# A change to a kernel

A Trainium2 kernel in raw Bass. Each change is traced through the code before it is run; then its result is given, and at the end why.

## The inputs

From the reference program:

~~~python
kernel_name = 'mk_conv_preact_d2_conv_nhwc256_9af07e'
~~~

The reference program's inputs, by name, type and shape:

~~~text
x: float32 [16, 112, 112, 256]
L0_conv_kernel: float32 [3, 3, 256, 1]
L1_conv_ca_w1: float32 [16, 256]
L1_conv_ca_w2: float32 [256, 16]
L1_conv_lsa_w: float32 [7, 7, 2, 1]
L1_conv_A: float32 [1, 16]
L1_conv_d_w: float32 [1, 1]
L1_conv_d_b: float32 [1]
L1_conv_B_w: float32 [16, 1]
L1_conv_B_b: float32 [16]
L1_conv_C_w: float32 [16, 1]
L1_conv_C_b: float32 [16]
L1_conv_bn_gamma: float32 [256]
L1_conv_bn_beta: float32 [256]
~~~

## The kernel

This version passes the check below. Parts that the changes do not touch are left out, as marked.

~~~python
import concourse.bass as bass
from concourse import mybir
from contextlib import ExitStack
def binary_conv_then_gated_ssm_block(
    nc: bass.Bass,
    x_d: bass.AP,
    conv_k_d: bass.AP,
    w1_d: bass.AP,
    w2_d: bass.AP,
    lsa_d: bass.AP,
    A_d: bass.AP,
    d_w_d: bass.AP,
# ... lines 13 to 20 left out
):
# ... lines 22 to 29 left out
    P = 128
    NB, H, W, C = x_d.shape
    HW = H * W
    NJ = C // P
    GS = C // 32
    RS = 16
    NS = H // RS
    SP = RS * W
    NT = SP // P
    TG = NT // 2
    TP = TG * P
    RT = TP // W
# ... lines 42 to 45 left out
    PACK = 1024.0
    HALF = (PACK + 1) / 2
    ROUND = 1.5 * 2 ** 23 * PACK
    KS, PAD = 7, 3
    NST = A_d.shape[1]
    NRED = w1_d.shape[2]
    GI = min(P // NST, NB)
    NGRP = NB // GI
    NPQ = HW // P
    TC = 896
    YW = TC // 4
# ... lines 57 to 62 left out
    ssm_d = nc.dram_tensor("ssm_scratch", (NGRP, 3, GI, HW), fp32, kind="Internal").ap()
    y_d = nc.dram_tensor("y_scratch", (NGRP, HW // YW, 32, YW), fp32, kind="Internal").ap()
    bands_d = nc.dram_tensor("bands_scratch", (H, KS * 2 * H), fp32, kind="Internal").ap()
    gate_d = nc.dram_tensor("gate_scratch", (NB, HW // (SP // 4), 3, SP // 4), bf16, kind="Internal").ap()
    ctx = ExitStack()
    with ctx:
# ... lines 69 to 72 left out
        def sem(name):
            return ctx.enter_context(nc.semaphore(name))
# ... lines 75 to 80 left out
        xc = [sb(f"xc{b}", [P, NJ, SP]) for b in range(2)]
# ... lines 82 to 89 left out
        hsum = sb("hsum", [P, SP])
# ... lines 91 to 94 left out
        scratch = sb("scratch", [P, 4 * TP], fp16)
# ... lines 96 to 131 left out
        par = sb("par", [P, NB, 2 * NJ])
# ... lines 133 to 138 left out
        bank = [psum[:, b * 1024:(b + 1) * 1024] for b in range(4)]
        turn = bank[0:2]
# ... lines 141 to 147 left out
        NU = H2 // RT
# ... lines 149 to 165 left out
        class Steps:
            def __init__(self, eng, done, base):
                self.eng, self.done, self.base, self.n = eng, done, base, 0
            def __call__(self, ins):
                ins.then_inc(self.done, 1)
                self.n += 1
                self.eng.wait_ge(self.done, self.base + self.n)
# ... lines 173 to 207 left out
        stored = [[sem(f"stored{u}_{j}") for j in range(NJ)] for u in range(NU)]
# ... lines 209 to 243 left out
        def ring(i, c):
# ... lines 245 to 247 left out
        def tile(n):
            u, part, j = (n // 4 - 1) % NU, n // 2 % 2, n % 2
# ... lines 250 to 260 left out
        first_ring = (tile_ps, turn[0], turn[1])
        def turns(b, ring, n):
            return (n + ring - 1 - b) // ring
        KP = P // GI
        NQ = HW // KP
        R = GI * NST
        KR = 2 * GI
# ... lines 268 to 273 stand in the diff
        BR = BW // W
        assert BR * W == BW
        FP = NB * WQ
        NF = KS * 2 * H
        xcf = [xc[k][:, :, :].rearrange("p j n -> p (j n)") for k in range(2)]
        spare = last_unit[:, :, :, :].rearrange("p j a n -> p (j a n)")
        after_signs = signs_raw[:, :].bitcast(fp32)
        GR = NS * BW // 2
        bands_flat = stage[0:H, 0:NF]
        bands = bands_flat.rearrange("p (d k h) -> p d k h", d=KS, k=2)
        fpad = [stage[0:H, NF + k * FP:NF + (k + 1) * FP].rearrange("p (b w) -> p b w", w=WQ) for k in range(2)]
        assert NF + 2 * FP <= 3 * SP
        low_fp = NF + FP + FP // 2
        assert low_fp + NQ <= NF + 2 * FP and 4 * NQ <= 4 * TP and 5 * NQ <= 4 * SP
        px = [[spare[:, k * NQ:(k + 1) * NQ] for k in range(4)] + [stage[:, low_fp:low_fp + NQ]],
              [xcf[0][:, k * NQ:(k + 1) * NQ] for k in range(4)] + [xcf[1][:, 0:NQ]]]
        assert NGRP == 2 and 4 * NQ <= 2 * SP
        hs = [after_signs[0:R, GR + k * TC:GR + (k + 1) * TC] for k in range(2)]
        decay = [after_signs[0:R, GR + (2 + k) * TC:GR + (3 + k) * TC] for k in range(ND)]
        WS = GR + (2 + ND) * TC
        w_dx, w_y = after_signs[:, WS:WS + KW], after_signs[:, WS + KW:WS + KW + 32]
# ... lines 295 to 305 stand in the diff
        NCG = NC // NGRP
        feat_in = sem("feat_in")
        s_raw = sem("s_raw")
        pads_made = sem("pads_made")
        conv_in = sem("conv_in")
        bands_in = sem("bands_in")
        weights_made = sem("weights_made")
        sel_turned = sem("sel_turned")
        sel_made = sem("sel_made")
# ... lines 315 to 329 stand in the diff
        s_made = sem("s_made")
        s_sig = sem("s_sig")
        split_made = sem("split_made")
        gates_out = sem("gates_out")
# ... lines 334 to 340 stand in the diff
            return bank[n % 2][:, 512:512 + YW] if n < NCG else bank[3][:, n % 2 * 512:n % 2 * 512 + YW]
        def halves_of(w):
            return [(q, min(q + 512, w)) for q in range(0, w, 512)]
        def small_ps(i):
            return tile_ps if i < NB - 1 else turn[1]
        def store_px(sp, g, k, t):
            sp.dma_start(ssm_d[g, k, :, :].rearrange("i (k n) -> (i k) n", k=KP), t).then_inc(ssm_out[g], 16)
        def load_m(sp, g, t):
            sp.dma_start(t, feat_d[0, g * GI:(g + 1) * GI, :].rearrange("b (k n) -> (b k) n", k=KP)).then_inc(feat_in, 16)
        def load_features(sp, g):
# ... lines 351 to 372 stand in the diff
            q = c0 // YW
            sp.dma_start(y_d[g, q:q + 4, :, :].rearrange("q r n -> (q r) n"), yrow[n % 2]).then_inc(y_out[n % 2], 16)
        def delta_step(dve, g, k):
# ... lines 376 to 385 left out
            if k == 0:
                ins = nc.vector.tensor_scalar(z, m, dcol[:, 0:1], dcol[:, 1:2], ALU.mult, ALU.add)
            elif k == 1:
                ins = nc.vector.scalar_tensor_tensor(e, z, -1.0, z, ALU.mult, ALU.min)
            elif k == 2:
                ins = nc.vector.tensor_scalar(u, e, 1.0, None, ALU.add)
            elif k == 3:
                ins = nc.vector.scalar_tensor_tensor(e, u, -1.0, e, ALU.add, ALU.subtract)
            elif k == 4:
                ins = nc.vector.tensor_tensor(l, l, e, ALU.subtract)
            elif k == 5:
                ins = nc.vector.scalar_tensor_tensor(l, z, 0.0, l, ALU.max, ALU.add)
            elif k == 6:
                ins = nc.vector.tensor_tensor(u, l, m, ALU.mult)
            else:
                ins = nc.vector.tensor_tensor(e, u, m, ALU.mult)
            ins.then_inc(delta_steps, 1)
        def delta_exp(act, g):
            act.wait_ge(delta_steps, 8 * g + 2)
            nc.scalar.activation(px[g][2], px[g][2], ACT.Exp).then_inc(delta_act, 1)
# ... lines 406 to 408 left out
        def scan(dve, n):
            k, g, c0, w = chunks[n]
            dve.wait_ge(decay_made, n + 1)
            dve.wait_ge(dx_made, n + 1)
            if n >= 2:
# ... lines 414 to 426 stand in the diff
            if n >= 2:
                act.wait_ge(y_out[n % 2], 16 * (n // 2))
# ... lines 429 to 436 stand in the diff
                pe.wait_ge(scanned, n - 1)
# ... lines 438 to 444 stand in the diff
            if n >= 2:
                pe.wait_ge(y_evac, n - 1)
            for q in range(4):
                last = nc.tensor.matmul(y_ps(n)[32 * q:32 * (q + 1), :], w_y,
                                        hs[n % 2][:, q * YW:(q + 1) * YW], start=True, stop=True)
            last.then_inc(y_made, 1)
        def convolve(g, b, k):
            dw, f = divmod(k, 2)
            i0 = g * GI + b * IB
# ... lines 454 to 457 left out
        with nc.Block() as block:
            @block.sync
            def _(sp):
# ... lines 461 to 468 left out
                def load_g(i, c):
# ... lines 470 to 476 left out
                    sp.dma_start(xg[ring(i, c)], x1_d[i, :, :, c * TP:(c + 1) * TP].rearrange("j c n -> c j n")
                                 ).then_inc(g_in[ring(i, c)], 16)
# ... lines 479 to 494 left out
                sp.dma_start(lsa[:, :], lsa_d.broadcast_to([H, KS * KS * 2])).then_inc(lsa_in, 16)
# ... lines 496 to 504 left out
                sp.wait_ge(band_steps, KS * 2 * KS)
# ... lines 506 to 610 left out
            def _(act):
# ... lines 612 to 651 left out
                def apply_gate(i, c, resident=False):
# ... lines 653 to 663 left out
                    if not halved(i, c):
                        src = xt[:, 1, c * TP:(c + 1) * TP] if resident else xg[b][:, 1, :]
                        ins = nc.scalar.activation(xg[b][:, 1, :], src, ACT.Identity,
                                                   bias=gbias[:, i % 2, 1:2], scale=cur[i % 2][:, 1, 1:2])
                    ins.then_inc(gated, 1)
                def max_rows(i):
                    act.wait_ge(rows_turned, i + 1)
                    act.wait_ge(feats_out, i * 16 + 1)
                    nc.scalar.activation(pmax_rows[:, :], rows_ps, ACT.Identity).then_inc(rows_made, 1)
                def average(i, c):
                    s, b = c // 2, c // 2 % 2
                    act.wait_ge(summed, i * NP + c + 1)
                    if c % 2 == 0:
                        act.wait_ge(sum_out[b], i * (16 * turns(b, 2, NS)) + 16 * (s // 2) + 1)
                    nc.scalar.activation(srow[b][:, c % 2, :], sum_ps(c), ACT.Identity).then_inc(averaged, 1)
                for n in range(NTILE):
                    evacuate(0, n)
                def image(i):
                    first, more, channels = i == 0, i + 1 < NB, i >= 1
# ... lines 683 to 710 left out
                    square(i, NU - 1, 0, first)
                    square(i, NU - 1, 1, first)
                    if more and channels:
                        average(i - 1, 9)
# ... lines 715 to 724 stand in the diff
                gate_exp(NB - 1)
                apply_gate(NB - 2, 12)
                average(NB - 2, 10)
                apply_gate(NB - 2, 13)
                average(NB - 2, 11)
# ... lines 730 to 735 stand in the diff
                apply_gate(NB - 1, 1, True)
                average(NB - 2, 13)
                max_rows(NB - 2)
                for c in range(2, NP + 2):
                    if c < NP:
                        apply_gate(NB - 1, c, True)
                    if c - 1 < NCG:
                        make_decay(act, c - 1)
# ... lines 744 to 747 left out
            def _(dve):
# ... lines 749 to 763 left out
                for part in range(2):
                    for u in range(NS):
                        nc.vector.tensor_reduce(coef[:, :, part, u], kval[:, :, :], AX, ALU.add).then_inc(coef_steps, 1)
# ... lines 767 to 781 left out
                for dh in range(KS):
                    for m in range(2 * KS):
# ... lines 784 to 788 left out
                        else:
                            dve.wait_ge(band_steps, n - 2 * KS + 1)
# ... lines 791 to 793 left out
                        ins.then_inc(band_steps, 1)
# ... lines 795 to 1039 left out
            def _(pe):
                pe.wait_ge(consts_made, 14)
                def turn_tile(i, n):
# ... lines 1043 to 1045 left out
                    if j == 0:
                        pe.wait_ge(x_in[b], i * (16 * turns(b, 3, NP)) + 16 * (k // 3 + 1))
# ... lines 1048 to 1059 left out
                    ring = turned_ps(n) if i else first_ring[n % 3]
                    for t in range(TG):
                        ins = nc.tensor.transpose(ring[:, t * P:(t + 1) * P],
                                                  xin[b][:, t, j * P:(j + 1) * P], ident[:, :])
                    ins.then_inc(turned, 1)
# ... lines 1065 to 1067 left out
                def stat_sums(i):
                    pe.wait_ge(sums_made, i + 1)
                    nc.tensor.matmul(small_ps(i)[:, 1000:1000 + 2 * NJ], groups[:, :], st[:, 0:2, :].rearrange("p a j -> p (a j)"),
                                     start=True, stop=True).then_inc(st_made, 1)
                def hidden(i):
                    pe.wait_ge(fc_in_made, i + 1)
                    for j in range(NJ):
                        ins = nc.tensor.matmul(small_ps(i)[0:NRED, 960:962], w1[:, j, :], fc_in[:, j, :], start=j == 0, stop=j == NJ - 1)
                    ins.then_inc(hid_made, 1)
                def gate(i):
                    pe.wait_ge(hid_in, i + 1)
                    for j in range(NJ):
                        ins = nc.tensor.matmul(small_ps(i)[:, 980 + j:981 + j], w2[:, j * P:(j + 1) * P], hid[:, :],
                                               start=True, stop=True)
                    ins.then_inc(gate_made, 1)
                def channel_sums(i, c):
# ... lines 1084 to 1086 left out
                    for j in range(NJ):
                        for q in range(4):
                            ins = nc.tensor.matmul(sum_ps(c)[32 * q:32 * (q + 1), :], over_c[:, :],
                                                   xg[ring(i, c)][:, j, q * SQ:(q + 1) * SQ],
                                                   start=j == 0, stop=j == NJ - 1)
                    ins.then_inc(summed, 1)
                def blocks_back(i, c):
                    pe.wait_ge(maxed, i * NP + c + 1)
                    for q in range(2):
# ... lines 1096 to 1099 left out
                        for t in range(4 * q, min(4 * q + 4, TG)):
                            ins = nc.tensor.transpose(max_ps[q][:, (t - 4 * q) * P:(t - 4 * q + 1) * P],
                                                      xm[c % 2][:, t * P:(t + 1) * P],
                                                      ident[:, :])
                        ins.then_inc(max_turned, 1)
                for n in range(NTILE):
                    turn_tile(0, n)
                group_sums(0)
                pe.wait_ge(taps_made, 4 + 9 * NJ)
                def max_rows(i):
# ... lines 1110 to 1122 stand in the diff
                            last.then_inc(s_made, 1)
                def channels_late(i, c):
                    pe.wait_ge(averaged, i * NP + c - 1)
                    channel_sums(i, c)
                    blocks_back(i, c)
                def image(i):
                    first, more, channels = i == 0, i + 1 < NB, i >= 1
                    for h in range(NP):
# ... lines 1131 to 1142 left out
                        if u == 0:
# ... lines 1144 to 1149 left out
                            for t in range(9):
# ... lines 1151 to 1154 left out
                                ins = tap(1, t)
                        else:
                            for t in range(9):
# ... lines 1158 to 1164 left out
                                ins = tap(1, t)
                        ins.then_inc(convolved, 1)
# ... lines 1167 to 1176 left out
                    def turn_next(n):
                        if more:
# ... lines 1179 to 1181 left out
                    if more:
                        if channels:
                            blocks_back(i - 1, 9)
                            pe.wait_ge(evacuated, (i + 2) * NTILE)
# ... lines 1186 to 1205 stand in the diff
                for c in range(NP):
                    channels_late(NB - 1, c)
                    if c + 1 < NCG:
                        spread(pe, c + 1)
                    read_out(pe, c)
                max_rows(NB - 1)
        NN = 2 * NS
        NIT = NB // 2
        assert NB % 2 == 0
        slots = [xt[:, :, s * SP:(s + 1) * SP] for s in range(NS)]
        BW = SP // 4
        gate_rows = signs_raw[0:12, 0:NS * BW].bitcast(bf16)
        def load_gate(sp, arrived, place, s):
            sp.dma_start(gate_rows[:, s * BW:(s + 1) * BW],
                         gate_d[place, s * 4:(s + 1) * 4, :, :].rearrange("k q n -> (k q) n")
                         ).then_inc(arrived[s], 16)
# ... lines 1222 to 1225 left out
        def broadcast_gate(dst, s):
            for b in range(4):
                last = nc.tensor.matmul(dst[:, b, :], picked[:, b * P:(b + 1) * P],
                                        gate_rows[:, s * BW:(s + 1) * BW], start=True, stop=True)
            return last
        def fours(t):
            return t.rearrange("p (b n) -> p b n", b=4)
        curs = sb("curs", [P, 2, 2 * NJ])
        G0 = (3 * GW + 1) // 2
        g1_p = scratch[:, :].bitcast(fp32)[:, G0:G0 + NB * NS * NJ].rearrange("p (n j o) -> p n j o", n=2 * NS, j=NJ)
        g2_p = scratch[:, :].bitcast(fp32)[:, G0 + NB * NS * NJ:G0 + 2 * NB * NS * NJ].rearrange("p (n j o) -> p n j o", n=2 * NS, j=NJ)
        wsum = sb("wsum", [P, NB, 2 * NJ])
        bn = sb("bn", [P, 12, NJ])
        arrived3 = [sem(f"arrived3_{s}") for s in range(NS)]
        spread3 = sem("spread3")
# ... lines 1241 to 1246 stand in the diff
        bn_ln = sem("bn_ln")
        bn_exp = sem("bn_exp")
        gate_ps3 = [banks(psum[:, b * 2048:(b + 1) * 2048], BW) for b in range(2)]
        U3, Q3 = 3, 4
# ... lines 1251 to 1305 stand in the diff
                            sp.wait_ge(u_made3, it * (2 * NN) + 2 * (n + 1) + U3)
                            load_slot(sp, arrived3, it * 2 + n // NS, it * 2 + n // NS + 1, n % NS)
                step(0, True)
                if NIT > 2:
# ... lines 1310 to 1333 stand in the diff
                        for j in range(NJ):
                            act.wait_ge(u_made3, it * (2 * NN) + 2 * n + j + 1 + U3)
                            u = xc[n % 2][:, j, :]
                            nc.scalar.activation(u, u, ACT.Square,
                                                 accum_out=g2_p[:, n, j, bass.ds(it, 1)]).then_inc(squared3, 1)
                squares3(0)
                with act.Fori(1, NIT) as it:
                    squares3(it)
                act.wait_ge(bn_var, 1)
                nc.scalar.activation(bn[:, 4, :], bn[:, 3, :], ACT.Ln).then_inc(bn_ln, 1)
                act.wait_ge(bn_ln, 1)
                nc.scalar.activation(bn[:, 5, :], bn[:, 4, :], ACT.Exp, scale=-0.5).then_inc(bn_exp, 1)
            @block.vector
            def _(dve):
# ... lines 1348 to 1381 stand in the diff
                        h, s = divmod(n, NS)
                        if s == 0:
# ... lines 1384 to 1389 stand in the diff
                            nc.vector.scalar_tensor_tensor(
                                fours(xc[n % 2][:, j, :]), fours(slots[s][:, j, :]), curs[:, h, j:j + 1],
                                gate_ps3[n % 2], ALU.add, ALU.mult,
                                accum_out=g1_p[:, n, j, bass.ds(it, 1)]).then_inc(u_made3, 1)
# ... lines 1394 to 1399 stand in the diff
                    for h in range(2):
                        nc.vector.tensor_reduce(bnsum[:, h:NB:2, k * NJ:(k + 1) * NJ],
                                                t[:, h * NS:(h + 1) * NS, :, :].rearrange("p s j o -> p o j s"),
                                                AX, ALU.add).then_inc(reduced3, 1)
                steps = Steps(dve, bn_steps, 0)
                dve.wait_ge(reduced3, 4)
                count = 1.0 / (NB * HW)
                scales = par[:, :, NJ:2 * NJ]
# ... lines 1408 to 1417 left out
                dve.sem_inc(bn_var, 1)
# ... lines 1419 to 1426 left out
                steps(nc.vector.tensor_tensor(shift, betas[:, :], t, ALU.subtract))
                for j in range(NJ):
                    steps(nc.vector.tensor_scalar(par[:, :, NJ + j], par[:, :, NJ + j], scale[:, j:j + 1],
# ... lines 1430 to 1445 stand in the diff
                    for n in range(NN):
# ... lines 1447 to 1452 stand in the diff
        cur_made4 = sem("cur_made4")
        u_made4 = sem("u_made4")
        relu_made = sem("relu_made")
        x2_made = sem("x2_made")
# ... lines 1457 to 1461 left out
        E4, W4, X4 = 3, 1, 2
        def place(it, h):
            return (2 * it + h - 1) % NB if isinstance(it, int) else it * 2 + h - 1
        def image_at(it, h):
            return (2 * it + h - 2) % NB if isinstance(it, int) else it * 2 + h - 2
        with nc.Block() as block:
            @block.sync
            def _(sp):
                for s in range(NS):
                    sp.sem_inc(arrived4[s], 32)
                def step(it, more):
                    for n in range(NN):
                        h, s = divmod(n, NS)
                        sp.wait_ge(staged, it * (NN * TG) + (n + 1) * TG + E4)
                        sp.dma_start(out_strips[image_at(it, h), s * SP:(s + 1) * SP, :].rearrange("(p t) c -> p t c", t=NT),
                                     outs[n % 2][:, :, :]).then_inc(written[n % 2], 16)
                        if n < NS or more:
                            load_slot(sp, arrived4, image_at(it, h + 1), place(it, h + 1), s)
                step(0, True)
                if NIT > 2:
                    with sp.Fori(1, NIT - 1) as it:
                        step(it, True)
                step(NIT - 1, False)
                for b in range(2):
# ... lines 1486 to 1497 stand in the diff
                        if n + 2 < NN or more:
                            spread(it, n + 2)
                        pe.wait_ge(x2_made, it * (2 * NN) + 2 * (n + 1) + X4)
                        for k in range(TG):
                            if k != 3:
                                pe.wait_ge(staged, it * (NN * TG) + n * TG + (k if k > 3 else k + 1))
                            for v in range(2):
                                for j in range(NJ):
                                    block_in = slots[n % NS][:, j, :].rearrange("c (p t) -> c t p", t=NT)[:, 2 * k + v, :]
                                    last = nc.tensor.transpose(
                                        out_ps[k % 4][:, v * C + j * P:v * C + (j + 1) * P], block_in, ident[:, :])
                            last.then_inc(turned4, 1)
                step(0, True)
                if NIT > 2:
                    with pe.Fori(1, NIT - 1) as it:
                        step(it, True)
                step(NIT - 1, False)
            @block.scalar
            def _(act):
                act.sem_inc(staged, E4)
                for b in range(2):
                    act.sem_inc(written[b], W4)
                def relu(it, n):
                    h = n // NS % 2
                    for j in range(NJ):
                        act.wait_ge(u_made4, it * (2 * NN) + 2 * n + j + 1)
                        u = xc[n % 2][:, j, :]
                        nc.scalar.activation(u, u, ACT.Relu, bias=bn[:, 7, j:j + 1],
                                             scale=curs[:, h, NJ + j:NJ + j + 1]).then_inc(relu_made, 1)
                relu(0, 0)
                def step(it, more):
                    for n in range(NN):
                        if n + 1 < NN or more:
                            relu(it, n + 1)
                        act.wait_ge(written[n % 2], it * (16 * NS) + 16 * (n // 2) + W4)
                        for k in range(TG):
                            act.wait_ge(turned4, it * (NN * TG) + n * TG + k + 1)
                            nc.scalar.activation(outs[n % 2][:, 2 * k:2 * k + 2, :].rearrange("p t c -> p (t c)"),
                                                 out_ps[k % 4], ACT.Identity).then_inc(staged, 1)
                step(0, True)
                if NIT > 2:
                    with act.Fori(1, NIT - 1) as it:
                        step(it, True)
# ... lines 1541 to 1570 stand in the diff
                        step(it, True)
                step(NIT - 1, False)
def kernel(**inputs):
# ... lines 1574 to 1577 left out
    C = a["x"].shape[3]
# ... lines 1579 to 1603 left out
~~~

## The check

Each version is built for the chip and then run in the instruction-level simulator with its race detector on. The run must end, and the outputs must be finite and agree with the reference within bounds. A version can fail by a data race, a semaphore race, a deadlock, NaN or inf, wrong values, a read of memory that it has not written, or a refusal by the build. The simulator fills memory that was never written with NaN and refuses most reads of bytes that still belong to an earlier tile.

## Change 1, to the kernel above

~~~diff
--- before.py
+++ after.py
@@ -268,6 +268,7 @@
         RQ = 32
         KW = RQ + KR
         ND, NROW = 3, 2
+        ND1, NROW1 = 4, 4
         WQ = W + KS - 1
         GW = GI * W
         BW = SP // 4
@@ -295,11 +296,41 @@
         sel_dx = after_signs[0:KW, WS + KW + 32:WS + KW + 32 + R]
         assert 2 * (WS + KW + 32 + R) <= NJ * HP * WP
         rows = [spare[:, k * TC:(k + 1) * TC] for k in range(NROW)]
+        rows1 = [xcf[0][:, k * TC:(k + 1) * TC] for k in range(NROW1)]
+        decay1 = [xcf[1][0:R, k * TC:(k + 1) * TC] for k in range(ND1)]
         yrow = [spare[:, NROW * TC + k * YW:NROW * TC + (k + 1) * YW] for k in range(2)]
         assert NROW * TC + 2 * YW <= 4 * TP
         s_out = [hsum[0:H, k * GW:(k + 1) * GW] for k in range(2)]
+        s_map = hsum[0:H, 0:GW]
+        assert 2 * GW <= SP
         y_in = [stage[0:H, 3 * SP + k * GW:3 * SP + (k + 1) * GW] for k in range(2)]
-        split = scratch[0:H, :].bitcast(bf16)[:, 0:3 * GW].rearrange("p (k n) -> p k n", k=3)
+        split = [t[0:H, :].bitcast(bf16)[:, 0:3 * GW].rearrange("p (k n) -> p k n", k=3)
+                 for t in (spare[:, NROW * TC + 2 * YW:NROW * TC + 2 * YW + 3 * GW // 2], scratch[:, :])]
+        assert NROW * TC + 2 * YW + 3 * GW // 2 <= 4 * TP
+        NA = 64 // (TC // W)
+        last_out = [sem(f"last_out{q}") for q in range(3)]
+        def part_rows(part):
+            return (0, 64) if part == 0 else (64, H)
+        def strips_of(part):
+            r0, r1 = part_rows(part)
+            return range(r0 // RS, r1 // RS)
+        def store_last(eng, part, q):
+            r0, r1 = part_rows(part)
+            for a in range(BR):
+                eng.dma_start(gate_d[0, r0 // BR:r1 // BR, q, a * W:(a + 1) * W],
+                              split[1][r0 + a:r1:BR, q, (GI - 1) * W:GI * W]).then_inc(last_out[q], 16)
+        def load_y(eng, k, q, part=None):
+            r0, r1 = (0, H) if part is None else part_rows(part)
+            done = k * NCG + r1 // (TC // W)
+            for b in range(2):
+                eng.wait_ge(y_out[b], 16 * turns(b, 2, done))
+            if k >= 1:
+                eng.wait_ge(split_made, 1)
+            ya = YW // W
+            for a in range(ya):
+                eng.dma_start(y_in[q][r0 + a:r1:ya, :].rearrange("h (b w) -> h b w", w=W),
+                              y_d[k, r0 // ya:r1 // ya, q * GI:(q + 1) * GI, a * W:(a + 1) * W]
+                              ).then_inc(y_back[q], 16)
         order = list(range(NGRP))
         chunks = [(k, g, c0, min(TC, HW - c0)) for k, g in enumerate(order) for c0 in range(0, HW, TC)]
         NC = len(chunks)
@@ -315,15 +346,15 @@
         delta_steps = sem("delta_steps")
         delta_act = sem("delta_act")
         ssm_out = [sem(f"ssm_out{g}") for g in range(NGRP)]
-        rows_in = [sem(f"rows_in{b}") for b in range(NROW)]
-        spread_in = [sem(f"spread_in{b}") for b in range(ND)]
+        rows_in = [sem(f"rows_in{b}") for b in range(NROW + NROW1)]
+        spread_in = [sem(f"spread_in{b}") for b in range(ND + ND1)]
         dx_made = sem("dx_made")
         decay_made = sem("decay_made")
         scanned = sem("scanned")
         y_made = sem("y_made")
         y_evac = sem("y_evac")
         y_out = [sem(f"y_out{b}") for b in range(2)]
-        y_back = sem("y_back")
+        y_back = [sem(f"y_back{q}") for q in range(2)]
         y_steps = sem("y_steps")
         y_sum = sem("y_sum")
         y_sig = sem("y_sig")
@@ -334,7 +365,7 @@
         IB = max(1, 512 // W)
         assert GI == 2 * IB
         s_ps = [bank[2][0:H, b * 512:b * 512 + IB * W] for b in range(2)]
-        sel_ps = bank[2]
+        sel_ps = turn[0][:, 768:768 + P]
         def dx_ps(n):
             return bank[2] if n < NCG else bank[n % 2]
         def y_ps(n):
@@ -351,22 +382,34 @@
             for k in range(2):
                 sp.dma_start(fpad[k][:, g * GI:(g + 1) * GI, PAD:PAD + W],
                              feat_d[k, g * GI:(g + 1) * GI, :].rearrange("b (h w) -> h b w", w=W)).then_inc(conv_in, 16)
+        def rows_of(n):
+            if n < NCG:
+                return rows[n % NROW], rows_in[n % NROW], n // NROW + 1
+            b = (n - NCG) % NROW1
+            return rows1[b], rows_in[NROW + b], (n - NCG) // NROW1 + 1
+        def decay_of(n):
+            if n < NCG:
+                return decay[n % ND], spread_in[n % ND], n // ND + 1
+            b = (n - NCG) % ND1
+            return decay1[b], spread_in[ND + b], (n - NCG) // ND1 + 1
         def load_rows(sp, n):
             k, g, c0, w = chunks[n]
-            b = n % NROW
-            if n >= NROW:
-                sp.wait_ge(dx_made, n - NROW + 1)
+            ring = NROW1 if k else NROW
+            if n - k * NCG >= ring:
+                sp.wait_ge(dx_made, n - ring + 1)
+            place, done, _ = rows_of(n)
             for q, (q0, q1) in enumerate(halves_of(w)):
-                sp.dma_start(rows[b][q * RQ:q * RQ + KR, 0:q1 - q0],
-                             ssm_d[g, 0:2, :, c0 + q0:c0 + q1].rearrange("k i t -> (k i) t")).then_inc(rows_in[b], 16)
+                sp.dma_start(place[q * RQ:q * RQ + KR, 0:q1 - q0],
+                             ssm_d[g, 0:2, :, c0 + q0:c0 + q1].rearrange("k i t -> (k i) t")).then_inc(done, 16)
         def load_spread(sp, n):
             k, g, c0, w = chunks[n]
-            b = n % ND
-            if n >= ND:
-                sp.wait_ge(scanned, n - ND + 1)
-            sp.dma_start(decay[b][:, 0:w],
+            ring = ND1 if k else ND
+            if n - k * NCG >= ring:
+                sp.wait_ge(scanned, n - ring + 1)
+            place, done, _ = decay_of(n)
+            sp.dma_start(place[:, 0:w],
                          ssm_d[g, 2, :, c0:c0 + w].rearrange("i (o t) -> o i t", o=1).broadcast_to(
-                             [NST, GI, w])).then_inc(spread_in[b], 16)
+                             [NST, GI, w])).then_inc(done, 16)
         def store_y(sp, n):
             k, g, c0, w = chunks[n]
             sp.wait_ge(y_evac, n + 1)
@@ -414,13 +457,14 @@
                 dve.wait_ge(y_made, n - 1)
             if n >= 1:
                 dve.wait_ge(scanned, n)
-            nc.vector.tensor_tensor_scan(hs[n % 2][:, 0:w], decay[n % ND][:, 0:w], dx_ps(n)[0:R, 0:w],
+            nc.vector.tensor_tensor_scan(hs[n % 2][:, 0:w], decay_of(n)[0][:, 0:w], dx_ps(n)[0:R, 0:w],
                                          0.0 if c0 == 0 else hs[(n - 1) % 2][:, TC - 1:TC],
                                          ALU.mult, ALU.add).then_inc(scanned, 1)
         def make_decay(act, n):
             w = chunks[n][3]
-            act.wait_ge(spread_in[n % ND], 16 * (n // ND + 1))
-            nc.scalar.activation(decay[n % ND][:, 0:w], decay[n % ND][:, 0:w], ACT.Exp,
+            place, done, times = decay_of(n)
+            act.wait_ge(done, 16 * times)
+            nc.scalar.activation(place[:, 0:w], place[:, 0:w], ACT.Exp,
                                  scale=scol[0:R, 0:1]).then_inc(decay_made, 1)
         def evac_y(act, n):
             act.wait_ge(y_made, n + 1)
@@ -429,8 +473,8 @@
             nc.scalar.activation(yrow[n % 2], y_ps(n), ACT.Identity).then_inc(y_evac, 1)
         def spread(pe, n):
             k, g, c0, w = chunks[n]
-            b = n % NROW
-            pe.wait_ge(rows_in[b], 32 * (n // NROW + 1))
+            place, done, times = rows_of(n)
+            pe.wait_ge(done, 32 * times)
             if n < NCG:
                 pe.wait_ge(scanned, n)
             elif n >= 2:
@@ -438,7 +482,7 @@
             for q, (q0, q1) in enumerate(halves_of(w)):
                 r0 = q * RQ
                 last = nc.tensor.matmul(dx_ps(n)[0:R, q0:q1], sel_dx[r0:r0 + KR, :],
-                                        rows[b][r0:r0 + KR, 0:q1 - q0], start=True, stop=True)
+                                        place[r0:r0 + KR, 0:q1 - q0], start=True, stop=True)
             last.then_inc(dx_made, 1)
         def read_out(pe, n):
             pe.wait_ge(scanned, n + 1)
@@ -715,10 +759,6 @@
                     inverse_deviation(i)
                 for i in range(NB):
                     image(i)
-                act.wait_ge(s_made, 2)
-                for b in range(2):
-                    ins = nc.scalar.activation(s_out[0][:, b * IB * W:(b + 1) * IB * W], s_ps[b], ACT.Identity)
-                ins.then_inc(s_raw, 1)
                 hidden(NB - 1)
                 apply_gate(NB - 2, 11)
                 average(NB - 2, 9)
@@ -730,6 +770,10 @@
                 act.wait_ge(sel_turned, 1)
                 nc.scalar.activation(sel_dx, sel_ps[0:KW, 0:R], ACT.Identity).then_inc(sel_made, 1)
                 apply_gate(NB - 1, 0, True)
+                act.wait_ge(s_made, 2)
+                for b in range(2):
+                    ins = nc.scalar.activation(s_map[:, b * IB * W:(b + 1) * IB * W], s_ps[b], ACT.Identity)
+                ins.then_inc(s_raw, 1)
                 average(NB - 2, 12)
                 act.wait_ge(p2_params, 16 * (5 * GI + 2))
                 make_decay(act, 0)
@@ -1110,13 +1154,15 @@
                     pe.wait_ge(reduced, i * NRED_STEPS + NRED_STEPS)
                     nc.tensor.transpose(rows_ps, pmax[:, :], ident[:, :]).then_inc(rows_turned, 1)
                 def spatial(h):
-                    if h < 5:
+                    if h < 6:
                         return
-                    if h == 5:
+                    if h == 6:
                         pe.wait_ge(gexp_in, NB - 1)
                         pe.wait_ge(bands_in, 16)
                         pe.wait_ge(conv_in, 32)
-                    for m in range((h - 5) * 28 // 9, (h - 4) * 28 // 9):
+                    spatial_products((h - 6) * 3 // 2, (h - 5) * 3 // 2)
+                def spatial_products(m0, m1):
+                    for m in range(m0, m1):
                         b, k = m % 2, m // 2
                         last = convolve(0, b, k)
                         if k == 2 * KS - 1:
@@ -1186,20 +1232,24 @@
                             channel_sums(i - 1, 9)
                         group_sums(i + 1)
                     else:
-                        stat_sums(i)
+                            stat_sums(i)
                 for i in range(NB):
                     image(i)
+                spatial_products(12, 16)
                 hidden(NB - 1)
                 channels_late(NB - 2, 9)
                 gate(NB - 1)
+                spatial_products(16, 19)
                 for c in range(10, 12):
                     channels_late(NB - 2, c)
+                    spatial_products(19 + 3 * (c - 10), 22 + 3 * (c - 10))
                 pe.wait_ge(weights_made, 9)
-                pe.wait_ge(s_raw, 1)
                 nc.tensor.transpose(sel_ps[0:KW, 0:R], w_dx, ident[:, :]).then_inc(sel_turned, 1)
+                spatial_products(25, 28)
                 for c in range(12, NP):
                     channels_late(NB - 2, c)
                 max_rows(NB - 2)
+                pe.wait_ge(s_raw, 1)
                 pe.wait_ge(sel_made, 1)
                 pe.wait_ge(gexp_in, NB)
                 spread(pe, 0)
@@ -1241,6 +1291,7 @@
         u_made3 = sem("u_made3")
         cur_made3 = sem("cur_made3")
         squared3 = sem("squared3")
+        first_u = sem("first_u")
         reduced3 = sem("reduced3")
         bn_steps = sem("bn_steps")
         bn_var = sem("bn_var")
@@ -1251,55 +1302,51 @@
         with nc.Block() as block:
             @block.sync
             def _(sp):
-                def load_y(k):
-                    done = (k + 1) * NCG
-                    for b in range(2):
-                        sp.wait_ge(y_out[b], 16 * turns(b, 2, done))
-                    if k >= 1:
-                        sp.wait_ge(split_made, k)
-                    for q in range(2):
-                        for a in range(YW // W):
-                            sp.dma_start(y_in[q][a:H:YW // W, :].rearrange("h (b w) -> h b w", w=W),
-                                         y_d[k, :, q * GI:(q + 1) * GI, a * W:(a + 1) * W]
-                                         ).then_inc(y_back, 16)
                 def store_gates(k, i0, i1):
-                    sp.wait_ge(split_made, k + 1)
+                    sp.wait_ge(split_made, 2 * k + 1)
                     p0 = (k * GI + i0 + 1) % NB
                     for q in range(3):
                         for a in range(BR):
                             sp.dma_start(gate_d[p0:p0 + i1 - i0, :, q, a * W:(a + 1) * W].rearrange("b k w -> k b w"),
-                                         split[a:H:BR, q, :].rearrange("k (b w) -> k b w", w=W)[:, i0:i1, :]
+                                         split[k][a:H:BR, q, :].rearrange("k (b w) -> k b w", w=W)[:, i0:i1, :]
                                          ).then_inc(gates_out, 16)
                 load_m(sp, 1, px[1][0])
                 sp.wait_ge(pads_made, 3)
                 load_features(sp, 1)
-                load_y(0)
+                load_y(sp, 0, 0)
                 for k, t, n in ((2, 4, 14), (1, 3, 15), (0, 2, 16)):
                     sp.wait_ge(delta_steps, n)
                     store_px(sp, 1, k, px[1][t])
                 sp.wait_ge(ssm_out[1], 48)
-                for n in range(NCG, NCG + NROW):
+                load_rows(sp, NCG)
+                load_spread(sp, NCG)
+                load_rows(sp, NCG + 1)
+                load_spread(sp, NCG + 1)
+                for n in range(NCG + 2, NCG + NROW1):
                     load_rows(sp, n)
-                for n in range(NCG, NCG + ND):
                     load_spread(sp, n)
                 for n in range(NCG, NC):
-                    if n + NROW < NC:
-                        load_rows(sp, n + NROW)
-                    if n + ND < NC:
-                        load_spread(sp, n + ND)
+                    if n + NROW1 < NC:
+                        load_rows(sp, n + NROW1)
+                    if n + ND1 < NC:
+                        load_spread(sp, n + ND1)
                     if n > NCG:
                         store_y(sp, n - 1)
-                    if n == NCG + 8:
-                        store_gates(0, 0, GI)
+                    if n == NCG + NA:
+                        load_y(sp, 1, 0, 0)
                 store_y(sp, NC - 1)
-                load_y(1)
-                store_gates(1, GI - 1, GI)
+                load_y(sp, 1, 0, 1)
+                for part in range(2):
+                    sp.wait_ge(split_made, 2 + part)
+                    store_last(sp, part, 0)
+                    for q in range(3):
+                        sp.wait_ge(last_out[q], 16 * BR * (part + 1))
+                    for s in strips_of(part):
+                        sp.sem_inc(arrived3[s], 16)
+                        load_gate(sp, arrived3, 0, s)
+                store_gates(0, 0, GI)
+                store_gates(1, 0, GI - 1)
                 sp.wait_ge(gates_out, 96 * BR)
-                for s in range(NS):
-                    sp.sem_inc(arrived3[s], 16)
-                    load_gate(sp, arrived3, 0, s)
-                store_gates(1, 0, GI - 1)
-                sp.wait_ge(gates_out, 144 * BR)
                 def step(it, more):
                     for n in range(NN):
                         if n < NS or more:
@@ -1310,24 +1357,44 @@
                     with sp.Fori(1, NIT - 1) as it:
                         step(it, True)
                 step(NIT - 1, False)
+            @block.gpsimd
+            def _(pool):
+                load_y(pool, 0, 1)
+                load_y(pool, 1, 1, 0)
+                pool.wait_ge(split_made, 2)
+                store_last(pool, 0, 1)
+                load_y(pool, 1, 1, 1)
+                pool.wait_ge(split_made, 3)
+                store_last(pool, 1, 1)
             @block.scalar
             def _(act):
-                def sigmoid_y(k):
-                    act.wait_ge(y_sum, k + 1)
-                    nc.scalar.activation(y_in[0], y_in[0], ACT.Sigmoid).then_inc(y_sig, 1)
+                def sigmoid_y(n, r0, r1):
+                    act.wait_ge(y_sum, n + 1)
+                    nc.scalar.activation(y_in[0][r0:r1, :], y_in[0][r0:r1, :], ACT.Sigmoid).then_inc(y_sig, 1)
                 delta_exp(act, 1)
                 delta_log(act, 1)
-                act.wait_ge(s_made, 4)
-                for b in range(2):
-                    nc.scalar.activation(s_out[1][:, b * IB * W:(b + 1) * IB * W], s_ps[b], ACT.Sigmoid)
                 nc.scalar.activation(s_out[0], s_out[0], ACT.Sigmoid).then_inc(s_sig, 1)
-                sigmoid_y(0)
+                sigmoid_y(0, 0, H)
+                for n in range(NCG, NCG + 2):
+                    make_decay(act, n)
                 for n in range(NCG, NC):
-                    make_decay(act, n)
+                    if n + 2 < NC:
+                        make_decay(act, n + 2)
                     if n > NCG:
                         evac_y(act, n - 1)
+                    if n == NC - 3:
+                        act.wait_ge(s_made, 4)
+                        for b in range(2):
+                            ins = nc.scalar.activation(s_out[1][:, b * IB * W:(b + 1) * IB * W], s_ps[b], ACT.Sigmoid)
+                        ins.then_inc(s_sig, 1)
+                        sigmoid_y(1, *part_rows(0))
                 evac_y(act, NC - 1)
-                sigmoid_y(1)
+                act.wait_ge(split_made, 2)
+                store_last(act, 0, 2)
+                sigmoid_y(2, *part_rows(1))
+                act.wait_ge(split_made, 3)
+                store_last(act, 1, 2)
+                nc.scalar.preload_act_table_set("natural_log_exp_and_others")
                 act.sem_inc(squared3, Q3)
                 def squares3(it):
                     for n in range(NN):
@@ -1348,34 +1415,34 @@
                 for k in range(8):
                     delta_step(dve, 1, k)
                 YS = 7
-                def join_y(k):
-                    steps = Steps(dve, y_steps, k * YS)
-                    dve.wait_ge(y_back, 32 * (YW // W) * (k + 1))
-                    y0 = y_in[0].rearrange("h (b w) -> h b w", w=W)
-                    steps(nc.vector.tensor_tensor(y0, y0, fpad[0][:, k * GI:(k + 1) * GI, PAD:PAD + W], ALU.mult))
-                    steps(nc.vector.tensor_tensor(y_in[0], y_in[0], y_in[1], ALU.add))
+                def join_y(n, k, r0, r1):
+                    steps = Steps(dve, y_steps, n * YS)
+                    for q in range(2):
+                        dve.wait_ge(y_back[q], 16 * (YW // W) * (n + 1))
+                    y0 = y_in[0][r0:r1, :].rearrange("h (b w) -> h b w", w=W)
+                    steps(nc.vector.tensor_tensor(y0, y0, fpad[0][r0:r1, k * GI:(k + 1) * GI, PAD:PAD + W], ALU.mult))
+                    steps(nc.vector.tensor_tensor(y_in[0][r0:r1, :], y_in[0][r0:r1, :], y_in[1][r0:r1, :], ALU.add))
                     dve.sem_inc(y_sum, 1)
-                def split_gate(k):
-                    steps = Steps(dve, y_steps, k * YS + 2)
-                    s = s_out[k]
-                    if k == 0:
-                        dve.wait_ge(s_sig, 1)
-                    dve.wait_ge(y_sig, k + 1)
-                    if k >= 1:
-                        dve.wait_ge(gates_out, 48 * BR * k)
-                    steps(nc.vector.tensor_tensor(s, s, y_in[0], ALU.add))
-                    steps(nc.vector.tensor_copy(split[:, 0, :], s))
-                    steps(nc.vector.tensor_tensor(s, s, split[:, 0, :], ALU.subtract))
-                    steps(nc.vector.tensor_copy(split[:, 1, :], s))
-                    steps(nc.vector.tensor_tensor(s, s, split[:, 1, :], ALU.subtract))
-                    nc.vector.tensor_copy(split[:, 2, :], s).then_inc(split_made, 1)
-                join_y(0)
+                def split_gate(n, k, r0, r1):
+                    steps = Steps(dve, y_steps, n * YS + 2)
+                    s, parts = s_out[k][r0:r1, :], split[k][r0:r1, :, :]
+                    dve.wait_ge(s_sig, k + 1)
+                    dve.wait_ge(y_sig, n + 1)
+                    steps(nc.vector.tensor_tensor(s, s, y_in[0][r0:r1, :], ALU.add))
+                    steps(nc.vector.tensor_copy(parts[:, 0, :], s))
+                    steps(nc.vector.tensor_tensor(s, s, parts[:, 0, :], ALU.subtract))
+                    steps(nc.vector.tensor_copy(parts[:, 1, :], s))
+                    steps(nc.vector.tensor_tensor(s, s, parts[:, 1, :], ALU.subtract))
+                    nc.vector.tensor_copy(parts[:, 2, :], s).then_inc(split_made, 1)
+                join_y(0, 0, 0, H)
                 for n in range(NCG, NC):
                     scan(dve, n)
-                    if n == NCG + 4:
-                        split_gate(0)
-                join_y(1)
-                split_gate(1)
+                    if n == NCG + 2:
+                        split_gate(0, 0, 0, H)
+                    if n == NC - 3:
+                        join_y(1, 1, *part_rows(0))
+                    if n == NC - 1:
+                        split_gate(1, 1, *part_rows(0))
                 dve.sem_inc(u_made3, U3)
                 def sums3(it):
                     for n in range(NN):
@@ -1384,6 +1451,10 @@
                             nc.vector.tensor_copy(curs[:, h:h + 1, :], par[:, bass.ds(it * 2 + h, 1), :]
                                                   ).then_inc(cur_made3, 1)
                             dve.wait_ge(cur_made3, it * 2 + h + 1)
+                        if isinstance(it, int) and n == 0:
+                            join_y(2, 1, *part_rows(1))
+                        if isinstance(it, int) and n == 1:
+                            split_gate(2, 1, *part_rows(1))
                         dve.wait_ge(spread3, it * NN + n + 1)
                         for j in range(NJ):
                             dve.wait_ge(squared3, it * (2 * NN) + 2 * (n - 2) + j + 1 + Q3)
@@ -1394,6 +1465,12 @@
                 sums3(0)
                 with dve.Fori(1, NIT) as it:
                     sums3(it)
+                dve.wait_ge(spread3, NB * NS + 1)
+                dve.wait_ge(squared3, (NB * NS - 1) * NJ + Q3)
+                for j in range(NJ):
+                    nc.vector.scalar_tensor_tensor(
+                        fours(xc[0][:, j, :]), fours(slots[0][:, j, :]), curs[:, 1, j:j + 1],
+                        gate_ps3[0], ALU.add, ALU.mult).then_inc(first_u, 1)
                 dve.wait_ge(squared3, NB * NS * NJ + Q3)
                 dve.wait_ge(u_made3, NB * NS * NJ + U3)
                 for k, t in ((0, g1_p), (1, g2_p)):
@@ -1430,16 +1507,20 @@
                                                   None, ALU.mult))
             @block.tensor
             def _(pe):
-                pe.wait_ge(conv_in, 64)
-                for k in range(2 * KS):
-                    for b in range(2):
+                def spatial_products(m0, m1):
+                    for m in range(m0, m1):
+                        b, k = m % 2, m // 2
                         last = convolve(1, b, k)
                         if k == 2 * KS - 1:
                             last.then_inc(s_made, 1)
+                pe.wait_ge(conv_in, 64)
+                spatial_products(0, 12)
                 spread(pe, NCG)
                 for n in range(NCG, NC):
                     if n + 1 < NC:
                         spread(pe, n + 1)
+                    m = min(12 + 2 * (n - NCG), 28)
+                    spatial_products(m, min(m + 2, 28))
                     read_out(pe, n)
                 pe.wait_ge(y_evac, NC)
                 with pe.Fori(0, NIT) as it:
@@ -1447,6 +1528,8 @@
                         pe.wait_ge(arrived3[n % NS], it * 64 + 32 * (n // NS + 1))
                         pe.wait_ge(u_made3, it * (2 * NN) + 2 * (n - 1) + U3)
                         broadcast_gate(gate_ps3[n % 2], n % NS).then_inc(spread3, 1)
+                pe.wait_ge(u_made3, (NB * NS - 1) * NJ + U3)
+                broadcast_gate(gate_ps3[0], 0).then_inc(spread3, 1)
         outs = [stage[:, b * NJ * SP:(b + 1) * NJ * SP].rearrange("p (t c) -> p t c", c=C) for b in range(2)]
         arrived4 = [sem(f"arrived4_{s}") for s in range(NS)]
         spread4 = sem("spread4")
@@ -1486,12 +1569,12 @@
                     sp.wait_ge(written[b], 16 * NS * NIT + W4)
             @block.tensor
             def _(pe):
-                def spread(it, n, first=False):
+                def spread(it, n):
                     pe.wait_ge(arrived4[n % NS], it * 64 + 32 * (n // NS + 1))
-                    if not first:
-                        pe.wait_ge(u_made4, it * (2 * NN) + 2 * n)
+                    pe.wait_ge(u_made4, it * (2 * NN) + 2 * n)
                     broadcast_gate(gate_ps4, n % NS).then_inc(spread4, 1)
-                spread(0, 0, True)
+                pe.wait_ge(first_u, NJ)
+                pe.sem_inc(spread4, 1)
                 spread(0, 1)
                 def step(it, more):
                     for n in range(NN):
@@ -1541,30 +1624,35 @@
                 step(NIT - 1, False)
             @block.vector
             def _(dve):
-                def make_u(it, n, first=False):
+                def make_u(it, n):
                     h, s = n // NS % 2, n % NS
                     if s == 0:
                         nc.vector.tensor_copy(curs[:, h:h + 1, :], par[:, bass.ds(place(it, n // NS), 1), :]
                                               ).then_inc(cur_made4, 1)
                         dve.wait_ge(cur_made4, it * 2 + n // NS + 1)
                     dve.wait_ge(spread4, it * NN + n + 1)
-                    if not first:
-                        dve.wait_ge(x2_made, it * (2 * NN) + 2 * (n - 1) + X4)
+                    dve.wait_ge(x2_made, it * (2 * NN) + 2 * (n - 1) + X4)
                     for j in range(NJ):
                         nc.vector.scalar_tensor_tensor(
                             fours(xc[n % 2][:, j, :]), fours(slots[s][:, j, :]), curs[:, h, j:j + 1],
                             gate_ps4, ALU.add, ALU.mult).then_inc(u_made4, 1)
                 dve.sem_inc(x2_made, X4)
-                make_u(0, 0, True)
+                nc.vector.tensor_copy(curs[:, 0:1, :], par[:, bass.ds(place(0, 0), 1), :]).then_inc(cur_made4, 1)
+                dve.wait_ge(cur_made4, 1)
+                dve.wait_ge(first_u, NJ)
+                dve.sem_inc(u_made4, NJ)
                 def step(it, more):
                     for n in range(NN):
-                        if n + 1 < NN or more:
+                        first = isinstance(it, int) and it == 0 and n == 0
+                        if not first and (n + 1 < NN or more):
                             make_u(it, n + 1)
                         for j in range(NJ):
                             dve.wait_ge(relu_made, it * (2 * NN) + 2 * n + j + 1)
                             u = xc[n % 2][:, j, :]
                             x1 = slots[n % NS][:, j, :]
                             nc.vector.tensor_tensor(x1, u, x1, ALU.add).then_inc(x2_made, 1)
+                        if first:
+                            make_u(it, n + 1)
                 step(0, True)
                 if NIT > 2:
                     with dve.Fori(1, NIT - 1) as it:
~~~

### Trace

1. Hunks in order.
 - 268: ND1, NROW1 = 4, 4.
 - 295: `rows1` over xc[0], `decay1` over xc[1], `s_map`, `split` doubled (tail of `spare`, and `scratch`), `last_out`, `part_rows`, `store_last`, per-queue `load_y`.
 - 315/334: more `rows_in`/`spread_in`, `y_back` per q, `sel_ps` moved to turn[0][:, 768:896].
 - 351–438: ring helpers, used by `load_rows`, `load_spread`, `scan`, `make_decay`, `spread`.
 - 715/730, 1110, 1186: first-block spatial products spread out, and the `s_raw` evacuation and wait moved later.
 - 1241/1251: `first_u`; SP, Pool, ACT and DVE programs of the middle block, with the last group's y and gate handled in row parts 0:64 and 64:H.
 - 1394, 1430, 1447: `first_u` products, the middle block's spatial products spread out, and one extra gate spread.
 - 1486, 1541: the last block starts from those products.

2. Sizes. TC = 896 and YW = 224. `BR * W == BW` with BW = 4W gives BR = 4. `part_rows`, strips of RS = 16 and `GI == 2*IB` fit W = H = 112: SP = 1792, TP = 896, GW = 896, GI = 8, NB = 16, NCG = 14, NC = 28, NS = 7, NN = 14, NA = 8. The finding below does not depend on these.

3. Space. `rows1` and `decay1` each span 4*896 = 3584 = 2*SP, exactly one xc buffer. In `spare`: rows 0..1792, yrow to 2240, split[0] to 3584 = 4*TP. split[1] takes 1344 fp32 words of `scratch`, and `g1_p` starts at G0 = 1344. Nothing overlaps.

4. Does `rows1` overwrite px[1] too soon? SP loads it after `sp.wait_ge(ssm_out[1], 48)`. The stores before that wait for delta_steps 14, 15 and 16, the last DVE step. That wait closes it for px.

5. Ring counts. n = 14..17 use `decay1` slots 0..3 without a wait. n = 18 waits scanned >= 15 (chunk 14 scanned) and spread_in reaches 32. n = 27 is slot 1 and waits scanned >= 24, so chunk 23, the former user, is done. `make_decay` runs two ahead: ACT at n = 25 makes 27, loaded by SP at n = 23. The counts hold.

6. y loads. `load_y(.., 1, q, 0)` has done = 14 + 8 = 22 and waits y_out[0], y_out[1] >= 176. Can store 22 fill that count early? `evac_y(22)` itself waits y_out[0] >= 176, so no. SP issues the q = 0 load at n = 22, after `store_y(21)`. y_back[q] goes 32, 64, 96. The third load needs all 28 stores, hence scan 27, which follows DVE's `join_y(1, ...)` and its wait for 64. No mixing.

7. Scan tail. DVE at n = 25 scans and joins part 0. ACT at n = 25 makes decay 27, evacuates 24, waits s_made >= 4 and takes the sigmoid. PE's m = 12 + 2*(n-14) reaches 28 after n = 21, so s_made is 4. DVE at n = 27 runs `split_gate(1, ...)` with s_sig >= 2 and y_sig >= 2, both posted at ACT's n = 25. split_made becomes 2. evac 27 follows scanned 28. This stretch progresses.

8. ACT after `evac_y(act, NC - 1)`, in order:
 - `act.wait_ge(split_made, 2)`: met.
 - `store_last(act, 0, 2)`.
 - `sigmoid_y(2, *part_rows(1))`: waits y_sum >= 3.
 - `act.wait_ge(split_made, 3)`.
 - `store_last(act, 1, 2)`, the table preload.
 - only then `act.sem_inc(squared3, Q3)`, with Q3 = 4.

9. DVE after the last scan: `dve.sem_inc(u_made3, U3)`, then `sums3(0)`. At it = 0, n = 0 it copies curs and runs `join_y(2, 1, ...)`, which needs y_back[q] >= 96. SP and Pool issue those loads once y_out is complete and, for Pool, split_made >= 2. y_sum becomes 3. ACT passes `sigmoid_y(2)`, y_sig becomes 3, and ACT stops at split_made >= 3.

10. Does spread3 reach 1? SP waits last_out[0..2] >= 64 for part 0. SP, Pool and ACT have each issued their part 0 stores before blocking. SP then adds 16 and loads 16 on arrived3[0..3]. PE at n = 0 waits arrived3[0] >= 32, y_evac 28 and u_made3 >= -2 + 3 = 1; all are met. spread3 = 1 and DVE passes its spread3 wait.

11. DVE at n = 0, j = 0 next executes `dve.wait_ge(squared3, it * (2 * NN) + 2 * (n - 2) + j + 1 + Q3)` = 0 - 4 + 0 + 1 + 4 = 1. Who has incremented squared3? Its increments are ACT's `sem_inc(squared3, Q3)` and the Square activations in `squares3`, both after ACT's wait for split_made >= 3. It reads 0.

12. Who raises split_made to 3? Only `split_gate(2, 1, *part_rows(1))`, under `if isinstance(it, int) and n == 1`, after the whole j loop of n = 0 on DVE. So DVE at n = 0 waits for squared3 >= 1 from ACT, and ACT waits for split_made >= 3 from DVE's n = 1. Can another increment release either? The final wait `squared3 >= NB*NS*NJ + Q3` accounts for a single Q3 plus the squares, and the code has no second source. Before the change `act.sem_inc(squared3, Q3)` followed `sigmoid_y(1)` and DVE finished its last split before `sums3`, so no cycle existed.

13. Can the semaphore add slip past the blocked wait on ACT? Each engine has one instruction stream with one program counter. The wait and the `sem_inc` are both in ACT's, so the later one is not reached.

14. Other places. Pool also stops at split_made >= 3, and SP stops at last_out[q] >= 128 for part 1. Both are consequences of the cycle. In the first block, moving `s_raw` behind `max_rows(NB - 2)` and `sel_ps` into turn[0] depends on where `rows_ps`, `sum_ps`, `max_ps` and `tile_ps` lie; those lines are left out, so no fault is shown there. PE's order (sel transpose, then products 25..28) matches ACT's (sel_turned, then s_made), so no cycle arises there. The last block's `first_u` handoff adds u_made4 and spread4 in matching amounts, but the run would not reach it.

15. Weighing. The DVE–ACT cycle on squared3 and split_made is met on every schedule in the middle block, at the first strip of `sums3(0)`. Nothing printed before it is a certain fault; a PSUM overlap in the first block is only conceivable from unseen lines. The forecast is a deadlock.

Verdict before the run: it deadlocks (chance of passing: 3 in 100).

### Result

The version deadlocked.

~~~text
DeadlockException: Deadlock detected!
simulate(): machine quiescent with 15 timeline(s) still parked — deadlock:
  Core 0: DVE waits for ACT, ACT waits for DVE.
  The program has branches, so an instruction said to be still to come may never run.
  Core 0: DVE is stuck at I-27241 (TensorScalarPtr, kernel.py:1461): squared3 (Sem225) is 0 and must be >= 1. ACT I-26748 (LoadActFuncSet, kernel.py:1397) would add 4, but comes 4 instructions after I-26744, where ACT is stuck; 56 more instructions would add to it.
  Core 0: ACT is stuck at I-26744 (DMACopy, kernel.py:320): split_made (Sem213) is 2 and must be >= 3. DVE I-27256 (TensorCopy, kernel.py:1436) would add 1, but comes 8 instructions after I-27241, where DVE is stuck.
  Core 0: SP is stuck at I-26326 (DMACopy, kernel.py:320): split_made (Sem213) is 2 and must be >= 3. DVE I-27256 (TensorCopy, kernel.py:1436) wo
~~~

## Trying a fix

Steps 11 and 12 already found it: DVE's squared3 (0, needs 1) awaits ACT's add of 4, while ACT's split_made (2, needs 3) awaits DVE's `split_gate` at n = 1. The cut SP line shows the same split_made shortage, a consequence as in step 14.

~~~diff
--- before.py
+++ after.py
@@ -1390,4 +1390,5 @@
                         sigmoid_y(1, *part_rows(0))
                 evac_y(act, NC - 1)
+                act.sem_inc(squared3, Q3)
                 act.wait_ge(split_made, 2)
                 store_last(act, 0, 2)
@@ -1396,5 +1397,4 @@
                 store_last(act, 1, 2)
                 nc.scalar.preload_act_table_set("natural_log_exp_and_others")
-                act.sem_inc(squared3, Q3)
                 def squares3(it):
                     for n in range(NN):
~~~

The credit of 4 covers both `j` products of n = 0 and n = 1, so DVE reaches the split. Reuse of xc[0] and xc[1] stays ordered by scanned, y_evac, y_out and y_back, and the total of squared3 is unchanged. The part 1 stores still follow SP's first last_out waits through spread3. The remaining risk is a hidden fault in the `first_u` handoff or the left-out layouts; the printed counts there agree. Chance of passing: 83 in 100.

The patched version passed the check.

The run confirms that the early credit breaks the cycle and that the middle and last blocks then run to the end; the patched version was not run on a chip. The patch cures the fault and gives up no overlap or part of the change. The printed lines show no second fault. By those lines the same cycle could also be broken on DVE, by running `split_gate(2, 1, ...)` before the `j` loop of n = 0; that version was not run. The pass does not prove each hunk alone, and the layouts in left-out lines stay unseen.

## Why change 1 failed

A priming increment must come, in its engine's stream, before any wait on work that the consumer reaches only after using the credit. The engines' single in-order streams give this rule. Before the change, the last split preceded `sums3`, which protected these lines. A chip would hang too (not run). The cycle lies in the code's own waits, and the Trainium skill's page "Debugging Trainium Hangs" names unsatisfiable semaphore waits as a cause of hangs.

The trace in hindsight. The forecast was right, with the right cause. Steps 11 and 12 decided it. Step 14 has one wrong detail where it says "SP stops at last_out[q] >= 128 for part 1": SP first executes `sp.wait_ge(split_made, 2 + part)`, so it stops at `split_made` >= 3, as the message prints. Step 14's doubt about `sel_ps` and the later `s_raw` rested on left-out lines. The patched version keeps both and passes, so the simulator finds no fault there; for the chip that settles nothing.

To carry over. When late work of one phase is interleaved into the next phase's loop on one engine, list the waits that the loop meets before that work, and check that the other engine gives its priming increments before it waits for that work.
